# A change to a kernel

A Trainium2 kernel in Tile for eight cores. Each change is traced through the code before it is run; then its result is given, and at the end why.

## The inputs

From the reference program:

~~~python
kernel_name = 'mk_conv_seq_d2_conv_nchw512_80eca2'
~~~

The reference program's inputs, by name, type and shape, before any split over the cores:

~~~text
x: bfloat16 [8, 512, 32, 32]
L0_conv_Wq: bfloat16 [512, 512]
L0_conv_bq: bfloat16 [512]
L0_conv_Wk: bfloat16 [512, 512]
L0_conv_bk: bfloat16 [512]
L0_conv_Wv: bfloat16 [512, 512]
L0_conv_bv: bfloat16 [512]
L0_conv_Wo: bfloat16 [512, 512]
L0_conv_bo: bfloat16 [512]
L0_conv_gamma: bfloat16 [512]
L0_conv_beta: bfloat16 [512]
L1_conv_gamma: bfloat16 [512]
L1_conv_beta: bfloat16 [512]
L1_conv_w_qkv: bfloat16 [1536, 512]
L1_conv_b_qkv: bfloat16 [1536]
L1_conv_w_proj: bfloat16 [512, 512]
L1_conv_b_proj: bfloat16 [512]
~~~

## The kernel

This version passes the check below. Lines that stand in the diff are not repeated here, as marked.

~~~python
import contextlib
import concourse.bass as bass
import concourse.tile as tile
from concourse import mybir
from concourse.libnrt import PhysicalAddress, get_dma_mask_from_physical, logical_to_physical_core_id
from concourse.masks import make_identity
BF = mybir.dt.bfloat16
F32 = mybir.dt.float32
ALU = mybir.AluOpType
ACTF = mybir.ActivationFunctionType
AX = mybir.AxisListType
ET = mybir.EngineType
EPS = 1e-5
def input_shard_spec():
    return {"x": (("core_a", "core_b", "hbm"), None, None, None)}
def kernel(tc, ins, outs):
    nc = tc.nc
    out = outs[0]
    V, S, G, T = nc.vector, nc.scalar, nc.gpsimd, nc.tensor
    groups = [list(range(8))]
    with tc.sbuf_pool(name="const", bufs=1) as cp, tc.sbuf_pool(name="work", bufs=2) as wp:
        with tc.sbuf_pool(name="l0", bufs=1) as lp:
            xs = lp.tile([128, 4, 1024], BF, name="xs")
            xv = ins["x"][0].rearrange("(k p) h w -> p k (h w)", p=128)
            for k in range(4):
                (nc.sync if k % 2 == 0 else nc.scalar).dma_start(out=xs[:, k, :], in_=xv[:, k, :])
            wnat = {}
            for i, n in enumerate(("Wv", "Wq", "Wk", "Wo")):
                w = lp.tile([128, 4, 512], BF, name="n" + n)
# ... lines 30 to 67 stand in the diff
                            pattern=[[-16, 8], [0, 16]], channel_multiplier=1)
            G.affine_select(out=gavg[:], in_=gavg[:], compare_op=ALU.is_ge, fill=0.0, base=15,
                            pattern=[[16, 8], [0, 16]], channel_multiplier=-1)
# ... lines 71 to 87 stand in the diff
                if cnt[0] % 2:
                    V.tensor_copy(dst, src)
# ... lines 90 to 166 stand in the diff
                        evac(bsb[:, p, :], ps[:])
                        T.matmul(pc[:, p:p + 1], lhsT=mbd[:, p, :], rhs=colb("L0_conv_bk", p), start=True, stop=True)
                    V.tensor_copy(c1[:], pc[:, 0:4])
                    at = lp.tile([128, 4, 512], BF, name="at")
                    for o in range(4):
                        ps = pm.tile([128, 512], F32, name="ps")
                        for p in range(4):
                            T.matmul(ps[:], lhsT=bsb[:, p, o * 128:(o + 1) * 128], rhs=woT[:, p, :],
                                     start=p == 0, stop=p == 3)
                        V.tensor_tensor(out=at[:, o, :], in0=ps[:], in1=identp[:, 384 - 128 * o:896 - 128 * o], op=ALU.add)
                    for c in range(4):
                        for p in range(4):
                            T.matmul(pc[:, 4 + c:5 + c], lhsT=woT[:, p, c * 128:(c + 1) * 128], rhs=c1[:, p:p + 1],
# ... lines 180 to 186 stand in the diff
                            for k in range(4):
                                T.matmul(ps[:], lhsT=at[:, k, c * 128:(c + 1) * 128], rhs=xs[:, k, h * 512:(h + 1) * 512],
                                         start=k == 0, stop=k == 3)
# ... lines 190 to 245 stand in the diff
                            T.matmul(pcp[:, c:c + 1], lhsT=wpT[:, k, c * 128:(c + 1) * 128], rhs=colb("L1_conv_b_qkv", 8 + k),
                                     start=k == 0, stop=k == 3)
                    V.tensor_tensor(out=dz, in0=pcp[:, 0:4], in1=d_, op=ALU.add)
                    V.tensor_tensor(out=dz, in0=dz, in1=col("L1_conv_b_proj"), op=ALU.add)
                    zr = cp.tile([128, 4, 1024], F32, name="zr")
# ... lines 251 to 283 stand in the diff
                    T.matmul(ps[:], lhsT=xn[:, k, s * 128:(s + 1) * 128], rhs=wT[:, k, 1024:1536],
# ... lines 285 to 325 stand in the diff
                    dst = logical_to_physical_core_id(base, arm.node_id_4)
# ... lines 327 to 363 stand in the diff
~~~

## The check

Each version is built for the chip and then run in the instruction-level simulator with its race detector on. The run must end, and the outputs must be finite and agree with the reference within bounds. A version can fail by a data race, a semaphore race, a deadlock, NaN or inf, wrong values, a read of memory that it has not written, or a refusal by the build. The simulator fills memory that was never written with NaN and refuses most reads of bytes that still belong to an earlier tile. Tile gives a tile its slot at its first write; tiles of one tag take their slots in the order in which the code first writes them, while other ready work may be reordered; a deadlock over slots is found when the kernel is built.

## Change 1, to the kernel above

~~~diff
--- before.py
+++ after.py
@@ -30,38 +30,56 @@
                 (nc.sync if i % 2 == 0 else nc.scalar).dma_start(
                     out=w[:], in_=ins["L0_conv_" + n].rearrange("(k p) o -> p k o", p=128))
                 wnat[n] = w
-            vecs = [("L0_conv_bq", 4), ("L0_conv_bk", 4), ("L0_conv_gamma", 4), ("L0_conv_beta", 4),
+            ident = cp.tile([128, 128], BF, name="ident")
+            make_identity(nc, ident[:])
+            S.preload_act_table_set("natural_log_exp_and_others")
+            epst = cp.tile([128, 1], F32, name="epst")
+            V.memset(epst[:], EPS)
+            half = cp.tile([128, 4], F32, name="half")
+            V.memset(half[:], 0.5)
+            xT = lp.tile([128, 8, 514], BF, name="xT")
+            V.memset(xT[:, :, 0:2], 1.0)
+            xh = cp.tile([128, 4, 3], BF, name="xh")
+            V.memset(xh[:], 0.0)
+            lrow = lp.tile([128, 512], BF, name="lrow")
+            V.memset(lrow[:], 0.0)
+            rrow = lp.tile([128, 512], BF, name="rrow")
+            V.memset(rrow[:], 0.0)
+            rsc = cp.tile([128, 1], F32, name="rsc")
+            vecs = [("L0_conv_bk", 4), ("L0_conv_gamma", 4), ("L0_conv_beta", 4),
                     ("L1_conv_gamma", 4), ("L1_conv_beta", 4), ("L1_conv_b_proj", 4), ("L1_conv_b_qkv", 12)]
-            vrow = lp.tile([40, 128], BF, name="vrow")
+            bq2 = lp.tile([2, 512], BF, name="bq2")
+            V.memset(bq2[:], 0.0)
+            bv2 = lp.tile([2, 512], BF, name="bv2")
+            G.dma_start(out=bq2[1:2, :], in_=ins["L0_conv_bq"][:].unsqueeze(0))
+            G.dma_start(out=bv2[:], in_=ins["L0_conv_bv"][:].unsqueeze(0).to_broadcast([2, 512]))
+            vrow = lp.tile([36, 128], BF, name="vrow")
             vo = {}
             off = 0
             for n, c in vecs:
-                nc.gpsimd.dma_start(out=vrow[off:off + c, :], in_=ins[n].rearrange("(k p) -> k p", p=128))
+                G.dma_start(out=vrow[off:off + c, :], in_=ins[n].rearrange("(k p) -> k p", p=128))
                 vo[n] = off
                 off += c
-            bvb = lp.tile([128, 512], BF, name="bvb")
-            nc.gpsimd.dma_start(out=bvb[:], in_=ins["L0_conv_bv"][:].unsqueeze(0).to_broadcast([128, 512]))
             wq1 = lp.tile([128, 12, 512], BF, name="wq1")
             wqv = ins["L1_conv_w_qkv"].rearrange("(k p) o -> p k o", p=128)
             for i in range(3):
                 nc.sync.dma_start(out=wq1[:, 4 * i:4 * i + 4, :], in_=wqv[:, 4 * i:4 * i + 4, :])
             wp1 = lp.tile([128, 4, 512], BF, name="wp1")
             nc.scalar.dma_start(out=wp1[:], in_=ins["L1_conv_w_proj"].rearrange("(k p) o -> p k o", p=128))
-            ident = cp.tile([128, 128], BF, name="ident")
-            make_identity(nc, ident[:])
             identp = lp.tile([128, 896], BF, name="identp")
             G.memset(identp[:], 0.0)
             G.tensor_copy(identp[:, 384:512], ident[:])
-            ones = cp.tile([128, 1], BF, name="ones")
-            V.memset(ones[:], 1.0)
-            xT = lp.tile([128, 8, 514], BF, name="xT")
-            V.memset(xT[:, :, 512:514], 1.0)
-            mbd = lp.tile([128, 4, 128], BF, name="mbd")
-            V.memset(mbd[:], 0.0)
+            bmask = lp.tile([128, 2, 64], BF, name="bmask")
+            G.memset(bmask[:], 1.0)
+            G.affine_select(out=bmask[:], in_=bmask[:], compare_op=ALU.is_ge, fill=0.0, base=0,
+                            pattern=[[-64, 2], [0, 64]], channel_multiplier=1)
+            G.affine_select(out=bmask[:], in_=bmask[:], compare_op=ALU.is_ge, fill=0.0, base=63,
+                            pattern=[[64, 2], [0, 64]], channel_multiplier=-1)
+            G.memset(rsc[:], 1024.0)
+            G.affine_select(out=rsc[:], in_=rsc[:], compare_op=ALU.is_ge, fill=1.0, base=-1,
+                            pattern=[[0, 1]], channel_multiplier=1)
             vaug = cp.tile([128, 8, 8, 65], BF, name="vaug")
             G.memset(vaug[:, :, :, 64:65], 1.0)
-            mhalf = cp.tile([128, 4], F32, name="mhalf")
-            V.memset(mhalf[:], -0.5)
             gavg = cp.tile([128, 8, 16], F32, name="gavg")
             G.memset(gavg[:], 1.0 / 16.0)
             G.affine_select(out=gavg[:], in_=gavg[:], compare_op=ALU.is_ge, fill=0.0, base=0,
@@ -71,17 +89,19 @@
             y = cp.tile([128, 4, 1024], BF, name="y")
             wT = cp.tile([128, 4, 1536], BF, name="wT")
             wpT = cp.tile([128, 4, 512], BF, name="wpT")
-            vcol = cp.tile([128, 40], F32, name="vcol")
-            vcolb = cp.tile([128, 40], BF, name="vcolb")
-            mv = cp.tile([128, 4, 2], F32, name="mv")
-            snd = cp.tile([128, 4, 3], F32, name="snd")
-            every = cp.tile([128, 8, 12], F32, name="every")
+            vcol = cp.tile([128, 36], F32, name="vcol")
+            vcolb = cp.tile([128, 36], BF, name="vcolb")
+            every = cp.tile([128, 8, 48], F32, name="every")
+            st = cp.tile([128, 4, 2, 6], F32, name="st")
             def col(n, i=0, c=4):
                 o = vo[n] + i
                 return vcol[:, o:o + c]
             def colb(n, i=0, c=1):
                 o = vo[n] + i
                 return vcolb[:, o:o + c]
+            def rsqrt_eps(dst, var):
+                S.activation(out=dst, in_=var, func=ACTF.Ln, bias=epst[:])
+                S.activation(out=dst, in_=dst, func=ACTF.Exp, scale=-0.5)
             cnt = [0]
             def evac(dst, src):
                 cnt[0] += 1
@@ -90,77 +110,74 @@
                 else:
                     S.copy(dst, src)
             with tc.psum_pool(name="ptr", bufs=3) as ptr:
-                def transp(dst, src_fn, n=4, rows=128):
-                    pt = ptr.tile([128, 512], BF, name="pt")
+                def transp(dst, src_fn, n=4):
+                    pt = ptr.tile([128, 1024], BF, name="pt")
                     for i in range(n):
                         T.transpose(pt[:, i * 128:(i + 1) * 128], src_fn(i), ident[:])
                     evac(dst, pt[:, :n * 128])
+                wvT = lp.tile([128, 4, 512], BF, name="wvT")
+                wqT = lp.tile([128, 4, 512], BF, name="wqT")
+                woT = lp.tile([128, 4, 512], BF, name="woT")
+                gsb = lp.tile([128, 4, 512], BF, name="gsb")
                 with tc.psum_pool(name="pg", bufs=1) as pg:
-                    gps = [pg.tile([128, 513 - 128 * i if i else 512], F32, name=f"g{i}") for i in range(4)]
-                    xh0 = pg.tile([128, 1], F32, name="xh0")
-                    for j in range(8):
-                        transp(xT[:, j, 0:512], lambda i: xs[:, i, j * 128:(j + 1) * 128])
-                        for i in range(4):
-                            T.matmul(gps[i][:], lhsT=xT[:, j, i * 128:(i + 1) * 128],
-                                     rhs=xT[:, j, i * 128:(513 if i else 512)], start=j == 0, stop=j == 7)
-                        T.matmul(xh0[:], lhsT=xT[:, j, 0:128], rhs=xT[:, j, 512:513], start=j == 0, stop=j == 7)
-                    wvT = lp.tile([128, 4, 512], BF, name="wvT")
-                    wqT = lp.tile([128, 4, 512], BF, name="wqT")
-                    woT = lp.tile([128, 4, 512], BF, name="woT")
-                    gsb = lp.tile([128, 4, 512], BF, name="gsb")
-                    xh = cp.tile([128, 4], BF, name="xh")
-                    for i in range(4):
-                        evac(gsb[:, i, i * 128:512], gps[i][:, 0:512 - 128 * i])
-                    V.tensor_copy(xh[:, 0:1], xh0[:])
-                    for i in range(1, 4):
-                        V.tensor_copy(xh[:, i:i + 1], gps[i][:, 512 - 128 * i:513 - 128 * i])
-                    xhb = lp.tile([128, 4, 128], BF, name="xhb")
-                    for i in range(4):
-                        V.tensor_copy(xhb[:, i, :], xh[:, i:i + 1].to_broadcast([128, 128]))
+                    gps = [pg.tile([128, 129 + 128 * i if i < 3 else 512], F32, name=f"g{i}") for i in range(4)]
+                    xh3 = pg.tile([128, 1], F32, name="xh3")
+                    for i in range(4):
+                        pt = ptr.tile([128, 1024], BF, name="pt")
+                        for j in range(8):
+                            T.transpose(pt[:, j * 128:(j + 1) * 128], xs[:, i, j * 128:(j + 1) * 128], ident[:])
+                        for g in range(2):
+                            evac(xT[:, 4 * g:4 * g + 4, 2 + i * 128:130 + i * 128],
+                                 pt[:, 512 * g:512 * g + 512].rearrange("p (a b) -> p a b", a=4))
+                        for j in range(8):
+                            T.matmul(gps[i][:], lhsT=xT[:, j, 2 + i * 128:130 + i * 128],
+                                     rhs=xT[:, j, (2 if i == 3 else 1):130 + 128 * i], start=j == 0, stop=j == 7)
+                            if i == 3:
+                                T.matmul(xh3[:], lhsT=xT[:, j, 2 + i * 128:130 + i * 128], rhs=xT[:, j, 1:2],
+                                         start=j == 0, stop=j == 7)
+                        o = 0 if i == 3 else 1
+                        evac(gsb[:, i, 0:128 * (i + 1)], gps[i][:, o:o + 128 * (i + 1)])
+                        V.tensor_copy(xh[:, i, 1:2], xh3[:] if i == 3 else gps[i][:, 0:1])
                     for i in range(4):
                         transp(wvT[:, i, :], lambda e: wnat["Wv"][:, e, i * 128:(i + 1) * 128])
-                    for j in range(1, 4):
-                        transp(gsb[:, j, 0:j * 128], lambda i: gsb[:, i, j * 128:(j + 1) * 128], n=j)
                     for i in range(4):
                         transp(wqT[:, i, :], lambda e: wnat["Wq"][:, e, i * 128:(i + 1) * 128])
-                    pv = ptr.tile([128, 512], BF, name="pt")
-                    T.transpose(pv[:, 0:40], vrow[:], ident[0:40, 0:40])
-                    V.tensor_copy(vcol[:], pv[:, 0:40])
-                    V.tensor_copy(vcolb[:], pv[:, 0:40])
-                with tc.psum_pool(name="pm", bufs=3) as pm, tc.psum_pool(name="pm2", bufs=1) as pm2:
-                    t1 = lp.tile([128, 4, 4, 130], BF, name="t1")
-                    for k in range(4):
-                        V.tensor_copy(t1[:, k, :, 128:129], xh[:, k:k + 1].unsqueeze(1).to_broadcast([128, 4, 1]))
+                    for j in range(3):
+                        transp(gsb[:, j, (j + 1) * 128:512], lambda i: gsb[:, j + 1 + i, j * 128:(j + 1) * 128], n=3 - j)
+                    pv = ptr.tile([128, 1024], BF, name="pt")
+                    T.transpose(pv[:, 0:36], vrow[:], ident[0:36, 0:36])
+                    V.tensor_copy(vcol[:], pv[:, 0:36])
+                    V.tensor_copy(vcolb[:], pv[:, 0:36])
+                with tc.psum_pool(name="pm", bufs=4) as pm, tc.psum_pool(name="pm2", bufs=1) as pm2:
+                    t1 = lp.tile([128, 4, 512], BF, name="t1")
                     for o in range(4):
                         ps = pm.tile([128, 512], F32, name="ps")
                         for k in range(4):
                             T.matmul(ps[:], lhsT=gsb[:, k, o * 128:(o + 1) * 128], rhs=wvT[:, k, :],
                                      start=k == 0, stop=k == 3)
-                        evac(t1[:, o, :, 0:128], ps[:].rearrange("p (a b) -> p a b", a=4))
-                    vrb = lp.tile([128, 512], F32, name="vrb")
+                        evac(t1[:, o, :], ps[:])
                     ps = pm.tile([128, 512], F32, name="ps")
                     for k in range(4):
-                        T.matmul(ps[:], lhsT=xhb[:, k, :], rhs=wvT[:, k, :], start=k == 0, stop=k == 3)
-                    V.scalar_tensor_tensor(out=vrb[:], in0=bvb[:], scalar=1024.0, in1=ps[:], op0=ALU.mult, op1=ALU.add)
+                        T.matmul(ps[0:2, :], lhsT=xh[:, k, 1:3], rhs=wqT[:, k, :], start=k == 0, stop=k == 3)
+                    V.tensor_tensor(out=lrow[0:2, :], in0=ps[0:2, :], in1=bq2[:], op=ALU.add)
+                    ps = pm.tile([128, 512], F32, name="ps")
+                    for k in range(4):
+                        T.matmul(ps[0:2, :], lhsT=xh[:, k, 0:2], rhs=wvT[:, k, :], start=k == 0, stop=k == 3)
+                    V.scalar_tensor_tensor(out=rrow[0:2, :], in0=bv2[:], scalar=rsc[0:2, :], in1=ps[0:2, :],
+                                           op0=ALU.mult, op1=ALU.add)
+                    for i in range(4):
+                        transp(woT[:, i, :], lambda c: wnat["Wo"][:, c, i * 128:(i + 1) * 128])
                     bsb = lp.tile([128, 4, 512], BF, name="bsb")
                     c1 = cp.tile([128, 4], BF, name="c1")
+                    mbd = lp.tile([128, 4, 128], BF, name="mbd")
                     pc = pm2.tile([128, 8], F32, name="pc")
+                    psm = pm.tile([128, 512], F32, name="ps")
                     for p in range(4):
-                        ps = pm.tile([128, 512], F32, name="ps")
+                        q = slice(p * 128, (p + 1) * 128)
                         for k in range(4):
-                            T.matmul(ps[:, 0:129], lhsT=wqT[:, k, p * 128:(p + 1) * 128], rhs=t1[:, k, p, 0:129],
-                                     start=k == 0, stop=k == 3)
-                        tmp = wp.tile([128, 64], F32, name="mtmp")
-                        for r in range(2):
-                            q = slice(64 * r, 64 * r + 64)
-                            e = slice(p * 128 + 64 * r, p * 128 + 64 * r + 64)
-                            V.scalar_tensor_tensor(out=tmp[q, :], in0=bvb[q, e], scalar=ps[q, 128:129], in1=ps[q, q],
-                                                   op0=ALU.mult, op1=ALU.add)
-                            V.scalar_tensor_tensor(out=mbd[q, p, q], in0=vrb[q, e],
-                                                   scalar=vcol[q, vo["L0_conv_bq"] + p:vo["L0_conv_bq"] + p + 1],
-                                                   in1=tmp[q, :], op0=ALU.mult, op1=ALU.add)
-                    for i in range(4):
-                        transp(woT[:, i, :], lambda c: wnat["Wo"][:, c, i * 128:(i + 1) * 128])
+                            T.matmul(psm[:, q], lhsT=wqT[:, k, q], rhs=t1[:, k, q], start=k == 0, stop=False)
+                        T.matmul(psm[:, q], lhsT=lrow[:, q], rhs=rrow[:, q], start=False, stop=True)
+                        V.tensor_tensor(out=mbd[:, p, :], in0=psm[:, q], in1=bmask[:].rearrange("p a b -> p (a b)"), op=ALU.mult)
                     for p in range(4):
                         ps = pm.tile([128, 512], F32, name="ps")
                         T.matmul(ps[:], lhsT=mbd[:, p, :], rhs=wnat["Wk"][:, p, :], start=True, stop=True)
@@ -180,7 +197,6 @@
                                      start=p == 0, stop=p == 3)
                     cvec = cp.tile([128, 4], F32, name="cvec")
                     V.tensor_copy(cvec[:], pc[:, 4:8])
-                    st = cp.tile([128, 4, 2, 6], F32, name="st")
                     for c in range(4):
                         for h in range(2):
                             ps = pm.tile([128, 512], F32, name="ps")
@@ -190,56 +206,63 @@
                             V.bn_stats(out=st[:, c, h, :], in_=ps[:])
                             S.activation(out=y[:, c, h * 512:(h + 1) * 512], in_=ps[:], func=ACTF.Identity,
                                          bias=cvec[:, c:c + 1])
-                        V.bn_aggr(out=mv[:, c, :], in_=st[:, c, :, :].rearrange("p a b -> p (a b)"))
-                    V.tensor_tensor(out=mv[:, :, 0], in0=mv[:, :, 0], in1=cvec[:], op=ALU.add)
-                    V.memset(snd[:, :, 0], 1024.0)
-                    V.tensor_copy(snd[:, :, 1], mv[:, :, 0])
-                    V.tensor_scalar(out=snd[:, :, 2], in0=mv[:, :, 1], scalar1=1024.0, scalar2=None, op0=ALU.mult)
+                        stm = st[:, c, :, :].rearrange("p a (b e) -> p (a b) e", b=2)[:, :, 1]
+                        V.tensor_scalar(out=stm, in0=stm, scalar1=cvec[:, c:c + 1], scalar2=None, op0=ALU.add)
                     with tc.collective(replica_groups=groups, shared_outs=[every[:]], sems=1) as cc:
                         (recv,) = cc.sems
-                        inc = cc.remote_dma_broadcast_einops(every[:], snd[:].rearrange("p a b -> p (a b)"),
+                        inc = cc.remote_dma_broadcast_einops(every[:], st[:].rearrange("p a b c -> p (a b c)"),
                                                              remote_sem=recv, repeat="R p f -> S p R f")
                         cc.wait_inc(recv, inc, acquire=[every[:]])
+                    mv = cp.tile([128, 4, 2], F32, name="mv")
+                    for c in range(4):
+                        V.bn_aggr(out=mv[:, c, :], in_=st[:, c, :, :].rearrange("p a b -> p (a b)"))
+                    md = cp.tile([128, 2, 4], F32, name="md")
+                    G.tensor_tensor(out=md[:, 1, :], in0=mv[:, :, 1], in1=half[:], op=ALU.pow)
                     for i in range(4):
                         for g in range(3):
                             transp(wT[:, i, g * 512:(g + 1) * 512], lambda e: wq1[:, 4 * g + e, i * 128:(i + 1) * 128])
                     for i in range(4):
                         transp(wpT[:, i, :], lambda e: wp1[:, e, i * 128:(i + 1) * 128])
                     gmv = cp.tile([128, 4, 2], F32, name="gmv")
+                    ev = every[:].rearrange("p r (c f) -> p r c f", c=4)
                     for c in range(4):
-                        V.bn_aggr(out=gmv[:, c, :], in_=every[:, :, 3 * c:3 * c + 3])
-                    sm = cp.tile([128, 16, 4], F32, name="sm")
-                    veps, rstd, a_, d_, mE, t0, s_, t_, gv, grs, s1, dz = (sm[:, i, :] for i in range(12))
-                    mz2 = cp.tile([128, 2, 4], F32, name="mz2")
-                    V.tensor_scalar(out=veps, in0=gmv[:, :, 1], scalar1=EPS, scalar2=None, op0=ALU.add)
-                    G.tensor_tensor(out=rstd, in0=veps, in1=mhalf[:], op=ALU.pow)
+                        V.bn_aggr(out=gmv[:, c, :], in_=ev[:, :, c, :])
+                    sm = cp.tile([128, 8, 4], F32, name="sm")
+                    rstd, a_, d_, t0, gv, grs, t_, dz = (sm[:, i, :] for i in range(8))
+                    rsqrt_eps(rstd, gmv[:, :, 1])
+                    V.tensor_tensor(out=md[:, 0, :], in0=mv[:, :, 0], in1=gmv[:, :, 0], op=ALU.subtract)
                     V.tensor_tensor(out=a_, in0=rstd, in1=col("L0_conv_gamma"), op=ALU.mult)
+                    pr = cp.tile([128, 2, 4], F32, name="pr")
+                    mz = cp.tile([128, 3, 4], F32, name="mz")
+                    V.tensor_tensor(out=pr[:], in0=md[:], in1=a_.unsqueeze(1).to_broadcast([128, 2, 4]), op=ALU.mult)
+                    V.tensor_tensor(out=pr[:, 0, :], in0=pr[:, 0, :], in1=col("L0_conv_beta"), op=ALU.add)
+                    V.tensor_tensor(out=mz[:, 1:3, :], in0=pr[:], in1=pr[:], op=ALU.mult)
+                    pgn = pm2.tile([128, 8], F32, name="pc")
+                    ga = gavg[:].rearrange("p a b -> p (a b)")
+                    T.matmul(pgn[:, 0:4], lhsT=ga, rhs=pr[:, 0, :], start=True, stop=True)
+                    T.matmul(pgn[:, 4:8], lhsT=ga, rhs=mz[:, 1, :], start=True, stop=False)
+                    T.matmul(pgn[:, 4:8], lhsT=ga, rhs=mz[:, 2, :], start=False, stop=True)
+                    sd = cp.tile([128, 2, 4], F32, name="sd")
                     V.tensor_tensor(out=t0, in0=gmv[:, :, 0], in1=a_, op=ALU.mult)
                     V.tensor_tensor(out=d_, in0=col("L0_conv_beta"), in1=t0, op=ALU.subtract)
-                    V.tensor_tensor(out=t0, in0=mv[:, :, 0], in1=a_, op=ALU.mult)
-                    V.tensor_tensor(out=mz2[:, 0, :], in0=t0, in1=d_, op=ALU.add)
-                    V.tensor_tensor(out=t0, in0=a_, in1=a_, op=ALU.mult)
-                    V.tensor_tensor(out=t0, in0=t0, in1=mv[:, :, 1], op=ALU.mult)
-                    V.tensor_tensor(out=mE, in0=mz2[:, 0, :], in1=mz2[:, 0, :], op=ALU.mult)
-                    V.tensor_tensor(out=mz2[:, 1, :], in0=t0, in1=mE, op=ALU.add)
-                    pgn = pm2.tile([128, 8], F32, name="pc")
-                    T.matmul(pgn[:], lhsT=gavg[:].rearrange("p a b -> p (a b)"), rhs=mz2[:].rearrange("p a b -> p (a b)"),
-                             start=True, stop=True)
-                    gs = cp.tile([128, 2, 4], F32, name="gs")
-                    V.tensor_copy(gs[:].rearrange("p a b -> p (a b)"), pgn[:])
-                    V.tensor_tensor(out=gv, in0=gs[:, 0, :], in1=gs[:, 0, :], op=ALU.mult)
-                    V.tensor_tensor(out=gv, in0=gs[:, 1, :], in1=gv, op=ALU.subtract)
-                    V.tensor_scalar(out=gv, in0=gv, scalar1=0.0, scalar2=EPS, op0=ALU.max, op1=ALU.add)
-                    G.tensor_tensor(out=grs, in0=gv, in1=mhalf[:], op=ALU.pow)
-                    V.tensor_tensor(out=s1, in0=grs, in1=col("L1_conv_gamma"), op=ALU.mult)
-                    V.tensor_tensor(out=s_, in0=s1, in1=a_, op=ALU.mult)
-                    V.tensor_tensor(out=t0, in0=d_, in1=gs[:, 0, :], op=ALU.subtract)
-                    V.tensor_tensor(out=t0, in0=t0, in1=s1, op=ALU.mult)
-                    V.tensor_tensor(out=t_, in0=t0, in1=col("L1_conv_beta"), op=ALU.add)
+                    V.tensor_tensor(out=sd[:, 0, :], in0=a_, in1=col("L1_conv_gamma"), op=ALU.mult)
+                    gm = cp.tile([128, 4], F32, name="gm")
+                    V.tensor_copy(gm[:], pgn[:, 0:4])
+                    V.tensor_tensor(out=t0, in0=gm[:], in1=gm[:], op=ALU.mult)
+                    V.tensor_tensor(out=gv, in0=pgn[:, 4:8], in1=t0, op=ALU.subtract)
+                    V.tensor_scalar(out=gv, in0=gv, scalar1=0.0, scalar2=None, op0=ALU.max)
+                    rsqrt_eps(grs, gv)
+                    V.tensor_tensor(out=sd[:, 1, :], in0=d_, in1=gm[:], op=ALU.subtract)
+                    V.tensor_tensor(out=sd[:, 1, :], in0=sd[:, 1, :], in1=col("L1_conv_gamma"), op=ALU.mult)
+                    V.tensor_tensor(out=sd[:], in0=sd[:], in1=grs.unsqueeze(1).to_broadcast([128, 2, 4]), op=ALU.mult)
+                    V.tensor_tensor(out=t_, in0=sd[:, 1, :], in1=col("L1_conv_beta"), op=ALU.add)
                     xn = cp.tile([128, 4, 1024], BF, name="xn")
-                    for k in range(4):
-                        V.tensor_scalar(out=xn[:, k, :], in0=y[:, k, :], scalar1=s_[:, k:k + 1], scalar2=t_[:, k:k + 1],
-                                        op0=ALU.mult, op1=ALU.add)
+                    for h in range(2):
+                        hs = slice(h * 512, (h + 1) * 512)
+                        S.activation(out=xn[:, 3, hs], in_=y[:, 3, hs], func=ACTF.Identity, scale=sd[:, 0, 3:4], bias=t_[:, 3:4])
+                        for k in range(3):
+                            V.tensor_scalar(out=xn[:, k, hs], in0=y[:, k, hs], scalar1=sd[:, 0, k:k + 1], scalar2=t_[:, k:k + 1],
+                                            op0=ALU.mult, op1=ALU.add)
                     pcp = pm2.tile([128, 8], F32, name="pc")
                     for c in range(4):
                         for k in range(4):
@@ -251,33 +274,26 @@
                     for k in range(4):
                         G.tensor_scalar(out=zr[:, k, :], in0=y[:, k, :], scalar1=a_[:, k:k + 1], scalar2=dz[:, k:k + 1],
                                         op0=ALU.mult, op1=ALU.add)
+        chunks = [(0, 512), (512, 256), (768, 256)]
         qsb = cp.tile([128, 4, 1024], BF, name="qsb")
         ksb = cp.tile([128, 4, 1024], BF, name="ksb")
-        aT = cp.tile([128, 2, 4, 512], BF, name="aT")
-        a_sb = cp.tile([128, 2, 4, 512], BF, name="a_sb")
-        o_sb = cp.tile([128, 2, 4, 512], BF, name="o_sb")
-        ov = out.rearrange("b (k p) h w -> k p b (h w)", p=128)
-        with tc.psum_pool(name="psS", bufs=2) as psS, tc.psum_pool(name="psA", bufs=2) as psA, \
-                tc.psum_pool(name="psM", bufs=2) as psM, tc.sbuf_pool(name="pp", bufs=2, reuse_waits="tile") as ppool, tc.sbuf_pool(name="l1", bufs=1, reuse_waits="tile") as l1, \
-                contextlib.ExitStack() as es:
-            rcv = l1.tile([128, 2, 4, 7, 512], BF, name="rcv")
+        aT = cp.tile([128, 4, 1024], BF, name="aT")
+        a_sb = cp.tile([128, 8, 512], BF, name="a_sb")
+        o_sb = cp.tile([128, 8, 512], BF, name="o_sb")
+        ov = out.rearrange("b (k p) h w -> p b k (h w)", p=128)
+        with tc.psum_pool(name="psS", bufs=3) as psS, tc.psum_pool(name="psM", bufs=2) as psM, \
+                tc.sbuf_pool(name="pp", bufs=2, reuse_waits="tile") as ppool, \
+                tc.sbuf_pool(name="l1", bufs=1, reuse_waits="tile") as l1, contextlib.ExitStack() as es:
+            rcv = l1.tile([128, 8, 7, 512], BF, name="rcv")
             cc = es.enter_context(tc.collective(replica_groups=groups, shared_outs=[rcv[:]], sems=8))
-            def q_group(p, h):
+            def qk_group(w, p, h):
                 ps = psM.tile([128, 512], F32, name="ps")
                 for k in range(4):
-                    T.matmul(ps[:], lhsT=wT[:, k, p * 128:(p + 1) * 128], rhs=xn[:, k, h * 512:(h + 1) * 512],
-                             start=k == 0, stop=k == 3)
-                o = vo["L1_conv_b_qkv"] + p
-                V.tensor_scalar(out=qsb[:, p, h * 512:(h + 1) * 512], in0=ps[:], scalar1=vcol[:, o:o + 1], scalar2=None,
-                                op0=ALU.add)
-            def k_group(p, h):
-                ps = psM.tile([128, 512], F32, name="ps")
-                for k in range(4):
-                    T.matmul(ps[:], lhsT=wT[:, k, 512 + p * 128:512 + (p + 1) * 128], rhs=xn[:, k, h * 512:(h + 1) * 512],
-                             start=k == 0, stop=k == 3)
-                o = vo["L1_conv_b_qkv"] + 4 + p
-                V.tensor_scalar(out=ksb[:, p, h * 512:(h + 1) * 512], in0=ps[:], scalar1=vcol[:, o:o + 1], scalar2=None,
-                                op0=ALU.add)
+                    T.matmul(ps[:], lhsT=wT[:, k, 512 * w + p * 128:512 * w + (p + 1) * 128],
+                             rhs=xn[:, k, h * 512:(h + 1) * 512], start=k == 0, stop=k == 3)
+                o = vo["L1_conv_b_qkv"] + 4 * w + p
+                V.tensor_scalar(out=(qsb, ksb)[w][:, p, h * 512:(h + 1) * 512], in0=ps[:], scalar1=vcol[:, o:o + 1],
+                                scalar2=None, op0=ALU.add)
             def v_group(s):
                 ps = psM.tile([128, 512], F32, name="ps")
                 for k in range(4):
@@ -285,41 +301,63 @@
                              start=k == 0, stop=k == 3)
                 V.tensor_copy(vaug[:, s, :, 0:64], ps[:].rearrange("p (a b) -> p a b", a=8))
             P = {}
-            def s_step(p, h, s):
-                if (p, h) not in P:
-                    P[p, h] = ppool.tile([128, 8, 2, 512], BF, name="P")
-                ps = psS.tile([128, 2, 512], F32, name="s")
-                for r in range(2):
-                    q = slice(64 * r, 64 * r + 64)
-                    T.matmul(ps[:, r, :], lhsT=ksb[q, p, s * 128:(s + 1) * 128], rhs=qsb[q, p, h * 512:(h + 1) * 512],
-                             start=True, stop=True)
-                S.activation(out=P[p, h][:, s, :, :], in_=ps[:], func=ACTF.Exp, scale=0.125)
+            def s_batch(p, ch, b):
+                t0_, n = chunks[ch]
+                m = 512 // n
+                if (p, ch) not in P:
+                    P[p, ch] = ppool.tile([128, 8, 2, 512], BF, name="P")
+                slots = []
+                for i in range(2):
+                    s0 = (2 * b + i) * m
+                    ps = psS.tile([128, 2, 512], F32, name="s")
+                    for j in range(m):
+                        for r in range(2):
+                            q = slice(64 * r, 64 * r + 64)
+                            T.matmul(ps[:, r, j * n:(j + 1) * n], lhsT=ksb[q, p, (s0 + j) * 128:(s0 + j + 1) * 128],
+                                     rhs=qsb[q, p, t0_:t0_ + n], start=True, stop=True)
+                    slots.append((s0, ps))
+                for s0, ps in slots:
+                    S.activation(out=P[p, ch][:, s0:s0 + m, :, 0:n].rearrange("p s r n -> p r s n"),
+                                 in_=ps[:].rearrange("p r (s n) -> p r s n", n=n), func=ACTF.Exp, scale=0.125)
             av = {}
-            def av_group(p, h, g):
-                r, tt = g // 4, g % 4
+            def av_group(p, ch, g):
+                t0_, n = chunks[ch]
+                m = n // 128
+                r, tt = g // m, g % m
                 if tt == 0:
-                    av[r] = psA.tile([128, 4, 65], F32, name="av")
+                    av[r] = psM.tile([128, 512], F32, name="ps")
+                a = av[r][:, 0:m * 65].rearrange("p (t c) -> p t c", c=65)
                 for s in range(8):
-                    T.matmul(av[r][:, tt, :], lhsT=P[p, h][:, s, r, tt * 128:(tt + 1) * 128],
+                    T.matmul(a[:, tt, :], lhsT=P[p, ch][:, s, r, tt * 128:(tt + 1) * 128],
                              rhs=vaug[:, s, 2 * p + r, :], start=s == 0, stop=s == 7)
-                if tt == 3:
+                if tt == m - 1:
                     rc = wp.tile([128, 4, 1], F32, name="rc")
-                    V.reciprocal(rc[:], av[r][:, :, 64:65])
-                    V.tensor_tensor(out=a_sb[:, h, :, (2 * p + r) * 64:(2 * p + r + 1) * 64], in0=av[r][:, :, 0:64],
-                                    in1=rc[:].to_broadcast([128, 4, 64]), op=ALU.mult)
-            def at_group(h, k):
-                pt = psM.tile([128, 512], BF, name="ps")
-                for t in range(4):
-                    T.transpose(pt[:, t * 128:(t + 1) * 128], a_sb[:, h, t, k * 128:(k + 1) * 128], ident[:])
-                V.tensor_copy(aT[:, h, k, :], pt[:])
-            def proj_group(h, c):
+                    V.reciprocal(rc[:, 0:m, :], a[:, :, 64:65])
+                    V.tensor_tensor(out=a_sb[:, t0_ // 128:t0_ // 128 + m, (2 * p + r) * 64:(2 * p + r + 1) * 64],
+                                    in0=a[:, :, 0:64], in1=rc[:, 0:m, :].to_broadcast([128, m, 64]), op=ALU.mult)
+            def at_group(ch, k):
+                t0_, n = chunks[ch]
+                pt = psM.tile([128, 1024], BF, name="ps")
+                for t in range(n // 128):
+                    T.transpose(pt[:, t * 128:(t + 1) * 128], a_sb[:, t0_ // 128 + t, k * 128:(k + 1) * 128], ident[:])
+                V.tensor_copy(aT[:, k, t0_:t0_ + n], pt[:, 0:n])
+            def piece(ch, i):
+                return (i, [i]) if ch == 0 else (2 + 2 * ch + i, [2 * i, 2 * i + 1])
+            def proj_group(ch, i):
+                t0_, n = chunks[ch]
+                pi, cs = piece(ch, i)
                 ps = psM.tile([128, 512], F32, name="ps")
-                for k in range(4):
-                    T.matmul(ps[:], lhsT=wpT[:, k, c * 128:(c + 1) * 128], rhs=aT[:, h, k, :], start=k == 0, stop=k == 3)
-                V.tensor_tensor(out=o_sb[:, h, c, :], in0=ps[:], in1=zr[:, c, h * 512:(h + 1) * 512], op=ALU.add)
-                send(h, c)
-            def send(h, c):
-                sem = cc.sems[h * 4 + c]
+                for j, c in enumerate(cs):
+                    for k in range(4):
+                        T.matmul(ps[:, j * n:(j + 1) * n], lhsT=wpT[:, k, c * 128:(c + 1) * 128], rhs=aT[:, k, t0_:t0_ + n],
+                                 start=k == 0, stop=k == 3)
+                V.tensor_tensor(out=o_sb[:, pi, :].rearrange("p (c t) -> p c t", t=n), in0=ps[:].rearrange("p (c t) -> p c t", t=n),
+                                in1=zr[:, cs[0]:cs[-1] + 1, t0_:t0_ + n], op=ALU.add)
+                send(ch, i)
+            def send(ch, i):
+                t0_, n = chunks[ch]
+                pi, cs = piece(ch, i)
+                sem = cc.sems[pi]
                 for arm in tc.SwitchCoreId([ET.Pool, ET.SP], n=128):
                     me = arm.logical % 8
                     base = arm.logical - me
@@ -327,37 +365,53 @@
                     if me:
                         pa = PhysicalAddress.from_phys(dst)
                         mask = get_dma_mask_from_physical(arm.pa.phys, dst)
-                        cc.remote_dma(rcv[:, h, c, me - 1, :], o_sb[:, h, c, :], remote_sem=sem, pid=pa.pnc,
+                        cc.remote_dma(rcv[:, pi, me - 1, :], o_sb[:, pi, :], remote_sem=sem, pid=pa.pnc,
                                       routing_id=pa.rid, dma_engine_mask=mask)
                     else:
                         inc = sum(bin(get_dma_mask_from_physical(
                             logical_to_physical_core_id(base + r, arm.node_id_4), dst)).count("1") for r in range(1, 8))
-                        nc.sync.dma_start(out=ov[c, :, 0, h * 512:(h + 1) * 512], in_=o_sb[:, h, c, :])
-                        if (h, c) == (0, 0):
+                        for j, c in enumerate(cs):
+                            nc.sync.dma_start(out=ov[:, 0, c, t0_:t0_ + n], in_=o_sb[:, pi, j * n:(j + 1) * n])
+                        if pi == 0:
                             cc.wait_entry_barrier(synchronizes=[rcv[:]])
-                        cc.wait_inc(sem, inc, acquire=[rcv[:, h, c, :, :]])
-                        nc.sync.dma_start(out=ov[c, :, 1:8, h * 512:(h + 1) * 512], in_=rcv[:, h, c, :, :])
-            units = [(0, 0), (0, 1), (1, 0), (1, 1), (2, 0), (3, 0), (2, 1), (3, 1)]
-            fill = {i: [] for i in range(10)}
-            q_group(0, 0); k_group(0, 0); k_group(0, 1)
-            fill[0] = [lambda s=s: v_group(s) for s in range(8)] + [lambda: q_group(0, 1)]
-            fill[1] = [lambda: q_group(1, 0), lambda: k_group(1, 0), lambda: k_group(1, 1), lambda: q_group(1, 1)]
-            fill[2] = [lambda: q_group(2, 0), lambda: k_group(2, 0), lambda: k_group(2, 1), lambda: q_group(2, 1)]
-            fill[3] = [lambda: q_group(3, 0), lambda: k_group(3, 0), lambda: k_group(3, 1), lambda: q_group(3, 1)]
-            fill[7] = [lambda k=k: at_group(0, k) for k in range(4)] + [lambda c=c: proj_group(0, c) for c in range(4)]
-            for u, (p, h) in enumerate(units):
+                        cc.wait_inc(sem, inc, acquire=[rcv[:, pi, :, :]])
+                        for j, c in enumerate(cs):
+                            nc.sync.dma_start(out=ov[:, 1:8, c, t0_:t0_ + n], in_=rcv[:, pi, :, j * n:(j + 1) * n])
+            def q(p, h):
+                return lambda: qk_group(0, p, h)
+            def kk(p, h):
+                return lambda: qk_group(1, p, h)
+            units = [(p, ch) for ch in range(3) for p in range(4)]
+            fill = {i: [] for i in range(12)}
+            q(0, 0)(); kk(0, 0)(); kk(0, 1)()
+            fill[0] = [lambda s=s: v_group(s) for s in range(6)] + [q(1, 0), kk(1, 0), kk(1, 1)]
+            fill[1] = [lambda s=s: v_group(s) for s in range(6, 8)] + [q(2, 0), kk(2, 0), kk(2, 1)]
+            fill[2] = [q(3, 0), kk(3, 0), kk(3, 1)]
+            fill[3] = [q(0, 1), q(1, 1)]
+            fill[4] = [q(2, 1)]
+            fill[5] = [q(3, 1), lambda: at_group(0, 0), lambda: at_group(0, 1)]
+            fill[6] = [lambda: at_group(0, 2), lambda: at_group(0, 3), lambda: proj_group(0, 0)]
+            fill[7] = [lambda: proj_group(0, 1), lambda: proj_group(0, 2)]
+            fill[8] = [lambda: proj_group(0, 3)]
+            fill[9] = [lambda k=k: at_group(1, k) for k in range(4)]
+            fill[10] = [lambda: proj_group(1, 0)]
+            fill[11] = [lambda: proj_group(1, 1)] + [lambda k=k: at_group(2, k) for k in range(3)]
+            for u, (p, ch) in enumerate(units):
                 fl = fill[u]
                 done = 0
-                for s in range(8):
-                    s_step(p, h, s)
-                    while done < len(fl) * (s + 1) // 8:
+                nb = 4 if ch == 0 else 2
+                for b in range(nb):
+                    s_batch(p, ch, b)
+                    if u:
+                        pu = units[u - 1]
+                        ng = 2 * chunks[pu[1]][1] // 128
+                        for g in range(ng * b // nb, ng * (b + 1) // nb):
+                            av_group(*pu, g)
+                    while done < len(fl) * (b + 1) // nb:
                         fl[done]()
                         done += 1
-                    if u:
-                        av_group(*units[u - 1], s)
-            for g in range(8):
-                av_group(*units[7], g)
-            for k in range(4):
-                at_group(1, k)
-            for c in range(4):
-                proj_group(1, c)
+            for g in range(4):
+                av_group(*units[11], g)
+            at_group(2, 3)
+            for i in range(2):
+                proj_group(2, i)
~~~

### Trace

1. The diff in order:
   - Setup: `ident`, `epst`, `half`, `xh` [128,4,3], `lrow`/`rrow`, `rsc`, `bq2`/`bv2`, `bmask`. `vrow` shrinks to 36 rows, and the ones in `xT` move to columns 0:2.
   - Helpers: `vcol`/`vcolb` are 36 wide, `every` is [128,8,48], `rsqrt_eps` uses Ln then Exp.
   - Gram phase: pools `ptr` (3) and `pg` (`g0`..`g3`, `xh3`), lower triangle first.
   - Bias terms: a rank-2 product into `psm`, masked by `bmask` into `mbd`.
   - Statistics: `st` is sent whole, then aggregated. `pgn`, `sd` and `xn` are rebuilt.
   - Attention: three chunks, 12 units, `psS` 3 slots, `psM` 2 slots, and `av` moved to tag `ps`.
   - Output: `rcv` has 8 pieces, one semaphore each.
   - Schedule: new `fill` lists, and `av_group` now stands before the fill loop.

2. PSUM banks. `ptr` tiles are 1024 bf16 = 2048 bytes, one bank: 3 + (4 + 1) = 8. Then `ptr` 3 + `pm` 4 + `pm2` 1 = 8. Attention: `psS` 3 × 2 banks + `psM` 2 = 8. All fit exactly.

3. Does the triangle cover `gsb`? For i=0, `rhs` is `xT[:, j, 1:130]`, 129 columns, matching `g0`. For i=2 it is 1:386, 385 columns. For i=3 it is 2:514, 512 columns, with `xh3` taking column 1. Column 1 is ones from the memset, and blocks up to i are evacuated before use. The upper part for j=0 takes three transposes into 128:512, for j=2 one into 384:512. Every block is written.

4. Is the rank-2 term right? `xh[:, k, 1:3]` is (sum, 0), so `lrow` row 0 is Wq·sum and row 1 is bq from `bq2`. `xh[:, k, 0:2]` is (0, sum). `rsc` keeps 1024 where p-1 >= 0 and fills 1.0 at p=0, so `rrow` row 0 is bv and row 1 is 1024·bv + Wv·sum. That equals the removed `bvb`/`vrb` formula. Rows 2..127 are zero in both. `bmask` is one for p in [64a, 64a+63], the same diagonal blocks as before.

5. Can the shared `psm` bank lose a sum? Each of the four column groups closes before the next `start`. The Trainium skill's PSUM page says the first matmul clears written-bits and not data, so finished columns survive. In `pgn`, the 4:8 pair opens after 0:4 closes. Both hold.

6. Vector columns: six names of 4 plus 12 gives 36, matching `vrow`, `vcol` and `ident[0:36, 0:36]`.

7. Statistics. Each half yields two triples. `stm` picks index 1 of each, the mean, and adds `cvec`. The removed `snd` used the same count, mean, count·variance triple. `ev[:, :, c, :]` gives 8 × 12 values. `md[:, 1, :]` is sqrt(var); times `a_`, squared, it gives a²·var. The two matmuls add both squares. The values agree with the old form.

8. Score tiles. In chunk 1, n=256, m=2: b=0 gives s0 = 0, 2 and b=1 gives 4, 6. r selects the bank, and the two 64-row operand tiles write different banks. The exp views are both (r, s, n). Nothing is missed.

9. Does an `av` tile held across fillers in a two-slot `psM` block? Unit 1, b=0 opens `av[0]` at g=0; fillers then use the other slot and release it after their own evacuation; g=3 releases the first. With slots taken from the free ones, at most one is held at a time. No cycle appears.

10. Who writes Q and K before their reads? Unit 1 needs `q(1, 0)`, `kk(1, 0)`, `kk(1, 1)`: all nine entries of `fill[0]` finish in unit 0. Unit 4 needs `q(0, 1)` from `fill[3]`; unit 7 needs `q(3, 1)` from `fill[5]`. Satisfied.

11. Who writes V before its reads? `fill[0]` holds `v_group(s) for s in range(6)`, so after unit 0 `vaug[:, 0:6]` is full. `v_group(6)` and `v_group(7)` stand at the head of `fill[1]`, five entries, nb=4. Unit 1, b=0 runs `s_batch(1, 0, 0)`, then `for g in range(ng * b // nb, ng * (b + 1) // nb): av_group(*pu, g)` with ng=8, so g=0 and 1. Only afterwards does `while done < len(fl) * (b + 1) // nb` run, with limit 5·1//4 = 1, tracing `v_group(6)`. At b=1, g=2 and 3 come first, then limit 2 traces `v_group(7)`.

12. What does `av_group(0, 0, 0)` read? `for s in range(8)` uses `rhs=vaug[:, s, 2 * p + r, :]`, 65 columns, s=6 and 7 included. The only earlier write there is `G.memset(vaug[:, :, :, 64:65], 1.0)`, column 64. Columns 0:64 are written solely by `V.tensor_copy(vaug[:, s, :, 0:64], ...)` in `v_group`. Could reordering save it? Dependencies follow code order, so the later copy becomes a write after this read and is held behind it. The removed order ran fills before `av_group` and all eight `v_group` calls in unit 0; neither protection remains.

13. Remaining places. `at_group(2, 2)` follows both r of unit 10 within unit 11. Pieces: chunk 0 gives 0..3, chunk 1 gives 4, 5, chunk 2 gives 6, 7; eight semaphores suffice. The entry wait stays on piece 0, the first sent.

14. Weighing: step 12 is certain on every schedule, on every core. The bytes of `vaug` in columns 0:64 for s=6 and 7 have no writer before the matmul, and the recorded dependencies keep it so. They hold the simulator's NaN fill, so NaN could be the symptom reported, but the event met first is the read of never-written memory. The expected result is failure as an uninitialised read at the first attention-value group of unit 1.

Verdict before the run: it reads memory that it has not written, or goes out of bounds (chance of passing: 3 in 100).

### Result

The version read memory that it had not written, or went out of bounds.

~~~text
concourse.bass_interp.WorkerFailure: Worker process crashed during simulation: 1 (exit code 1), 2 (exit code 1), 3 (exit code 1), 4 (exit code 1), 5 (exit code 1), 6 (exit code 1), 7 (exit code 1), 8 (exit code 1)
Worker 1 raised RuntimeError: Attempt to read data for sbuf tensor vaug_165 (id: 26) accessed memory that's partially uninitialized
(The other workers' errors are in this exception's `raised`, and on stderr.)
~~~

## Trying a fix

Step 12, on step 11's order, found this fault: worker 1's `vaug_165` (id: 26), "partially uninitialized", is `vaug` with columns 0:64 of s=6 and 7 unwritten. All eight `v_group` calls must precede unit 1's `av_group`; moving two back into `fill[0]` supplies that.

~~~diff
--- before.py
+++ after.py
@@ -385,6 +385,6 @@
             fill = {i: [] for i in range(12)}
             q(0, 0)(); kk(0, 0)(); kk(0, 1)()
-            fill[0] = [lambda s=s: v_group(s) for s in range(6)] + [q(1, 0), kk(1, 0), kk(1, 1)]
-            fill[1] = [lambda s=s: v_group(s) for s in range(6, 8)] + [q(2, 0), kk(2, 0), kk(2, 1)]
+            fill[0] = [lambda s=s: v_group(s) for s in range(8)] + [q(1, 0), kk(1, 0), kk(1, 1)]
+            fill[1] = [q(2, 0), kk(2, 0), kk(2, 1)]
             fill[2] = [q(3, 0), kk(3, 0), kk(3, 1)]
             fill[3] = [q(0, 1), q(1, 1)]
~~~

Unit 0 now drains eleven fillers, with limits 2, 5, 8 and 11, and runs no `av_group`, so `vaug` is complete before unit 1. Unit 1's three fillers have limits 0, 1, 2 and 3, so no filler falls between g=0 and g=3, and one falls in the second half; two `psM` slots suffice. No tile is added. The remaining risk is a fault in the later chunks or the sends, which the early stop may have hidden. Chance of passing: 86 in 100.

The patched version passed the check.

The run confirms that the read of `vaug` is gone and that the later chunks and sends pass in the simulator; the patched version was not run on a chip. The patch cures the fault and gives up only the spread of two `v_group` calls into unit 1. The forecast's "one falls in the second half" is corrected: two do, after g=5 and after g=7. No second place needs mending.

## Why change 1 failed

The deciding rule comes from the check: a matmul like these may not read bytes that were never written. In Tile, tracing order decides which write a read waits for. Before the change the fills of each trip ran ahead of `av_group`, and all eight `v_group` calls stood in unit 0.

By the code a chip would be harmed too (not run). The late copies are ordered after these reads, so the matmuls would sum leftover SBUF bytes into head 0 of the first 512 tokens.

The trace in hindsight. Steps 11 and 12 decided the case and hold. The result settles step 14's doubt between a NaN and a refused read: the read was refused. The slot, bias-term and statistics steps (2 to 9) cover lines that the patched version keeps, so its pass agrees with them in the simulator. No second fault showed.

To carry over. When interleaved work lists are rebalanced, or consumers are moved ahead of the fill loop, count for the first consumer trip how many producer entries have been traced, and compare that with the full range the consumer loops over.
